# A change to a kernel

A Trainium2 kernel in Tile for eight cores. Each change is traced through the code before it is run; then its result is given, and at the end why.

## The reference

~~~python
import numpy as np
import jax
import jax.numpy as jnp
def _softmax(x, axis=-1):
    return jax.nn.softmax(x, axis=axis)
def _gelu(x):
    return jax.nn.gelu(x, approximate=True)
def _silu(x):
    return jax.nn.silu(x)
def _sigmoid(x):
    return jax.nn.sigmoid(x)
def _layernorm(x, axis=-1, eps=1e-05):
    m = jnp.mean(x, axis=axis, keepdims=True)
    v = jnp.var(x, axis=axis, keepdims=True)
    return (x - m) / jnp.sqrt(v + eps)
def _scatter_add(tgt, idx, src, axis=0):
    return tgt.at[idx].add(src)
def _segment_sum(src, seg, n):
    return jax.ops.segment_sum(src, seg, n)
kernel_name = 'mk_xattn_ffn_d1_seqx_r2_7ed6f2'
def setup_float32(seed: int=0):
    np.random.seed(seed)
    _w = jnp.asarray
    def _rec_inputs():
        import jax
        import jax.numpy as jnp
        _rk = jax.random.key(0)
        x = -0.0002928 + 1 * jax.random.normal(jax.random.fold_in(_rk, 1), (16, 224, 512), jnp.float32)
        _lenS = 224 - jax.random.randint(jax.random.fold_in(_rk, 7), (16,), 0, max(1, 224 // 4) + 1, jnp.int32)
        _lenS2 = 750 - jax.random.randint(jax.random.fold_in(_rk, 8), (16,), 0, max(1, 750 // 4) + 1, jnp.int32)
        _ctx_1024P = jax.random.normal(jax.random.fold_in(_rk, 11), (16, 16, 512), jnp.float32)
        _ctx_1024c = jax.random.dirichlet(jax.random.fold_in(_rk, 511), 0.3 * jnp.ones((16,), jnp.float32), (16, 750))
        _ctx_1024t = jnp.einsum('bsk,bkd->bsd', _ctx_1024c, _ctx_1024P)
        _ctx_1024t = _ctx_1024t * jax.lax.rsqrt(jnp.mean(jnp.square(_ctx_1024t)) + 1e-12) * 0.953939
        ctx_1024 = -1.39393e-06 + 0.999914 * (_ctx_1024t + 0.3 * jax.random.normal(jax.random.fold_in(_rk, 611), (16, 750, 512), jnp.float32))
        return (x, ctx_1024)
    x, ctx_1024 = _rec_inputs()
    def _L0_xattn_setup():
        import jax, jax.numpy as jnp
        import numpy as np
        EMBED_DIM = 512
        NUM_HEADS = 16
        HEAD_DIM = EMBED_DIM // NUM_HEADS
        key = jax.random.key(0)
        ks = jax.random.split(key, 7)
        B, S, E = (2, 1024, EMBED_DIM)
        bound = float(np.sqrt(6.0 / (E + E)))
        mkw = lambda k: jax.random.uniform(k, (E, E), jnp.float32, -bound, bound)
        return {'query': jax.random.normal(ks[0], (B, S, E), jnp.float32), 'key': jax.random.normal(ks[1], (B, S, E), jnp.float32), 'value': jax.random.normal(ks[2], (B, S, E), jnp.float32), 'Wq': mkw(ks[3]), 'Wk': mkw(ks[4]), 'Wv': mkw(ks[5]), 'Wo': mkw(ks[6])}
    _L0_xattn_all = _L0_xattn_setup()
    _L0_xattn_in = {k: v for k, v in _L0_xattn_all.items() if k in ('Wq', 'Wk', 'Wv', 'Wo')}
    del _L0_xattn_all
    def _L0_ffn_setup():
        import jax, jax.numpy as jnp
        import numpy as np
        HIDDEN = 512
        FF = 2048
        N_EXPERTS = 8
        CAP_FACTOR = 1.0
        B, S = (4, 1024)
        STD = 0.02
        def _gelu(x):
            return x * 0.5 * (1.0 + jax.lax.erf(x / 1.41421))
        key = jax.random.key(0)
        ks = jax.random.split(key, 6)
        x = jax.random.normal(ks[0], (B, S, HIDDEN), dtype=jnp.float32)
        W_sw = jax.random.normal(ks[1], (HIDDEN, N_EXPERTS), dtype=jnp.float32) * STD
        b_sw = jnp.zeros((N_EXPERTS,), dtype=jnp.float32)
        W1 = jax.random.normal(ks[2], (N_EXPERTS, HIDDEN, FF), dtype=jnp.float32) * STD
        b1 = jnp.zeros((N_EXPERTS, FF), dtype=jnp.float32)
        W2 = jax.random.normal(ks[3], (N_EXPERTS, FF, HIDDEN), dtype=jnp.float32) * STD
        b2 = jnp.zeros((N_EXPERTS, HIDDEN), dtype=jnp.float32)
        return {'x': x, 'W_sw': W_sw, 'b_sw': b_sw, 'W1': W1, 'b1': b1, 'W2': W2, 'b2': b2}
    _L0_ffn_all = _L0_ffn_setup()
    _L0_ffn_in = {k: v for k, v in _L0_ffn_all.items() if k in ('W_sw', 'b_sw', 'W1', 'b1', 'W2', 'b2')}
    del _L0_ffn_all
    return {'x': x, 'ctx_1024': ctx_1024, 'L0_xattn_Wq': _L0_xattn_in['Wq'], 'L0_xattn_Wk': _L0_xattn_in['Wk'], 'L0_xattn_Wv': _L0_xattn_in['Wv'], 'L0_xattn_Wo': _L0_xattn_in['Wo'], 'L0_ffn_W_sw': _L0_ffn_in['W_sw'], 'L0_ffn_b_sw': _L0_ffn_in['b_sw'], 'L0_ffn_W1': _L0_ffn_in['W1'], 'L0_ffn_b1': _L0_ffn_in['b1'], 'L0_ffn_W2': _L0_ffn_in['W2'], 'L0_ffn_b2': _L0_ffn_in['b2']}
def reference_float32(x, ctx_1024, L0_xattn_Wq, L0_xattn_Wk, L0_xattn_Wv, L0_xattn_Wo, L0_ffn_W_sw, L0_ffn_b_sw, L0_ffn_W1, L0_ffn_b1, L0_ffn_W2, L0_ffn_b2):
    import jax
    import jax.numpy as jnp
    def _L0_xattn_ref(query, key, value, Wq, Wk, Wv, Wo):
        import jax, jax.numpy as jnp
        import numpy as np
        EMBED_DIM = 512
        NUM_HEADS = 16
        HEAD_DIM = EMBED_DIM // NUM_HEADS
        B, L, E = query.shape
        H, D = (NUM_HEADS, HEAD_DIM)
        scale = D ** (-0.5)
        q = (query @ Wq.T).reshape(B, L, H, D) * scale
        k = (key @ Wk.T).reshape(B, -1, H, D)
        v = (value @ Wv.T).reshape(B, -1, H, D)
        scores = jax.nn.sigmoid(jnp.einsum('blhd,bshd->bhls', q, k))
        o = jnp.einsum('bhls,bshd->blhd', scores, v).reshape(B, L, E)
        return o @ Wo.T
    def _L0_ffn_ref(x, W_sw, b_sw, W1, b1, W2, b2):
        import jax, jax.numpy as jnp
        import numpy as np
        HIDDEN = 512
        FF = 2048
        N_EXPERTS = 8
        CAP_FACTOR = 1.0
        B, S = (4, 1024)
        STD = 0.02
        def _gelu(x):
            return x * 0.5 * (1.0 + jax.lax.erf(x / 1.41421))
        Bb, Ss, D = x.shape
        T = Bb * Ss
        E = W1.shape[0]
        capacity = int(CAP_FACTOR * T / E)
        xf = x.reshape(T, D)
        logits = xf @ W_sw + b_sw
        probs = jax.nn.softmax(logits, axis=-1)
        pmax = jnp.max(probs, axis=-1)
        routes = jnp.argmax(probs, axis=-1)
        factor = pmax / jax.lax.stop_gradient(pmax)
        xs = xf * factor[:, None]
        onehot = jax.nn.one_hot(routes, E, dtype=jnp.int32)
        pos = jnp.cumsum(onehot, axis=0) - 1
        pos_tok = jnp.take_along_axis(pos, routes[:, None], axis=1)[:, 0]
        keep = pos_tok < capacity
        pos_safe = jnp.where(keep, pos_tok, capacity)
        buf = jnp.zeros((E, capacity + 1, D), dtype=xs.dtype)
        buf = buf.at[routes, pos_safe].set(xs)
        buf = buf[:, :capacity]
        h = _gelu(jnp.einsum('ecd,edf->ecf', buf, W1) + b1[:, None, :])
        expert_out = jnp.einsum('ecf,efd->ecd', h, W2) + b2[:, None, :]
        gathered = expert_out[routes, jnp.minimum(pos_tok, capacity - 1)]
        final = jnp.where(keep[:, None], gathered, xs)
        return final.reshape(Bb, Ss, D)
    x = x + _L0_xattn_ref(_layernorm(x, axis=-1), ctx_1024, ctx_1024, L0_xattn_Wq, L0_xattn_Wk, L0_xattn_Wv, L0_xattn_Wo)
    x = x + _L0_ffn_ref(_layernorm(x, axis=-1), L0_ffn_W_sw, L0_ffn_b_sw, L0_ffn_W1, L0_ffn_b1, L0_ffn_W2, L0_ffn_b2)
    return x
_drawn_inputs = setup_float32
def setup_float32(seed=0):
    import zlib
    import numpy as np
    out = dict(_drawn_inputs(seed))
    spreads = {'L0_ffn_b_sw': (0.0, 0.8), 'L0_ffn_b1': (0.0, 2.0), 'L0_ffn_b2': (0.0, 2.0)}
    factors = {'L0_ffn_W_sw': 8.0, 'L0_ffn_W1': 8.0, 'L0_ffn_W2': 8.0}
    for name, (base, spread) in spreads.items():
        noise = np.random.default_rng([zlib.crc32(name.encode()), seed]).standard_normal(out[name].shape)
        drawn = base * np.exp(spread * noise) if base else spread * noise
        out[name] = jnp.asarray(drawn.astype(out[name].dtype))
    for name, factor in factors.items():
        out[name] = (out[name] * factor).astype(out[name].dtype)
    return out
def setup_inputs():
    return {k: jnp.asarray(v).astype(jnp.bfloat16) for k, v in setup_float32(0).items()}
def reference(**inputs):
    out = reference_float32(**{k: v.astype(jnp.float32) for k, v in inputs.items()})
    return jax.tree.map(lambda v: v.astype(jnp.bfloat16), out)
~~~

## The kernel

This version passes the check below.

~~~python
import concourse.bass as bass
from concourse import mybir
from concourse.replica_groups import get_cc_xor_peer_info
BF = mybir.dt.bfloat16
F32 = mybir.dt.float32
I32 = mybir.dt.int32
U32 = mybir.dt.uint32
ACT = mybir.ActivationFunctionType
ALU = mybir.AluOpType
ENG = mybir.EngineType
R8 = ("core_a", "core_b", "hbm")
D = 512
NB = 2
L = 224
ST = 6
SK = 125
TT = 4
TP = 112
NT = 32
FF = 2048
E = 8
DW = D // 2
ROW = DW + 2
BIG = 8192.0
UN = (128, 128, 128, 64)
TILES = [(u, h) for u in range(4) for h in range(UN[u] // 64)]
NQ = len(TILES)
GROUPS = [list(range(8))]
def input_shard_spec():
    return {
        "x": (R8, None, None),
        "ctx_1024": (R8, None, None),
        "L0_ffn_W1": (R8, None, None),
        "L0_ffn_b1": (R8, None),
        "L0_ffn_W2": (R8, None, None),
        "L0_ffn_b2": (R8, None),
    }
def kernel(tc, ins, outs):
    nc = tc.nc
    out = outs[0].rearrange("b l d -> (b l) d")
    x = ins["x"].rearrange("b l d -> (b l) d")
    ctx = ins["ctx_1024"].rearrange("b s d -> (b s) d")
    wd = {n: ins["L0_xattn_W" + n] for n in "kqvo"}
    wsw = ins["L0_ffn_W_sw"]
    bsw = ins["L0_ffn_b_sw"]
    w1 = ins["L0_ffn_W1"].rearrange("e d f -> (e d) f")
    b1 = ins["L0_ffn_b1"].rearrange("e f -> (e f)")
    w2 = ins["L0_ffn_W2"].rearrange("e f d -> (e f) d")
    b2 = ins["L0_ffn_b2"]
    xr = nc.dram_tensor("xr", [E, TT, TP, ROW], I32)
    with (
        tc.sbuf_pool(name="const", bufs=1) as cp,
        tc.sbuf_pool(name="work", bufs=3) as wp,
        tc.psum_pool(name="ps_big", bufs=3) as pb,
        tc.psum_pool(name="ps_small", bufs=2) as psm,
    ):
        rcnt = cp.tile([2 * E, E], BF, name="rcnt")
        ridx = cp.tile([128, E, 4], F32, name="ridx")
        idx_all = cp.tile([128, E, 4], I32, name="idx_all")
        y0_all = cp.tile([TP, E, 2, D], BF, name="y0_all")
        rows_all = [cp.tile([128, E // 2, D], BF, name="rows_all%d" % q) for q in range(NQ)]
        with (
            tc.collective(
                replica_groups=GROUPS,
                shared_outs=[xr[:, :, :, :], rcnt[:], ridx[:], idx_all[:], y0_all[:]] + [r[:] for r in rows_all],
                sems=7 + NQ,
            ) as cc,
            tc.manual_schedule(engines={ENG.PE, ENG.Activation, ENG.DVE, ENG.Pool}),
        ):
            _body(tc, nc, cc, cp, wp, pb, psm, out, x, ctx, wd, wsw, bsw, w1, b1, w2, b2, xr, rcnt, ridx, idx_all, y0_all, rows_all)
def _body(tc, nc, cc, cp, wp, pb, psm, out, x, ctx, wd, wsw, bsw, w1, b1, w2, b2, xr, rcnt, ridx, idx_all, y0_all, rows_all):
    V, S, P, G = nc.vector, nc.scalar, nc.tensor, nc.gpsimd
    pid = nc.vector.partition_id()
    pid_sp = nc.sync.partition_id()
    def to_rank0(dst, src, sem, acquire):
        for arm in tc.SwitchCoreId([ENG.Pool]):
            rank = arm.logical % 8
            masks = {r: get_cc_xor_peer_info(arm.logical - rank + r, r, node_id_4=arm.node_id_4) for r in range(8)}
            to = masks[rank]
            cc.remote_dma(dst(rank), src, remote_sem=sem, pid=to.peer_pid, routing_id=to.peer_routing_id, dma_engine_mask=to.peer_dma_mask)
            if rank == 0:
                cc.wait_inc(sem, sum(m.peer_dma_mask.bit_count() for m in masks.values()), acquire=acquire)
    early_cm = tc.sbuf_pool(name="early", bufs=1)
    ep = early_cm.__enter__()
    w_sb = {n: ep.tile([128, 4, D], BF, name="w_sb_" + n) for n in "kqv"}
    wv_ = {n: wd[n].rearrange("(m p) i -> p m i", p=128) for n in "kqvo"}
    ctx_sb = [ep.tile([SK, ST, D], BF, name="ctx_sb%d" % b, tag="ctx_sb") for b in range(1)]
    ctx_v = ctx.rearrange("(b p t) d -> p b t d", b=NB, t=ST)
    x_sb = cp.tile([TP, TT, D], BF, name="x_sb")
    x_v = x.rearrange("(j p) d -> p j d", p=TP)
    nc.sync.dma_start(out=w_sb["k"][:, 0], in_=wv_["k"][:, 0])
    nc.scalar.dma_start(out=x_sb[:, 0:2], in_=x_v[:, 0:2])
    nc.sync.dma_start(out=ctx_sb[0][:], in_=ctx_v[:, 0])
    nc.scalar.dma_start(out=w_sb["q"][:, 0], in_=wv_["q"][:, 0])
    nc.sync.dma_start(out=w_sb["v"][:], in_=wv_["v"])
    nc.sync.dma_start(out=w_sb["k"][:, 1:], in_=wv_["k"][:, 1:])
    nc.sync.dma_start(out=w_sb["q"][:, 1:], in_=wv_["q"][:, 1:])
    nc.sync.dma_start(out=x_sb[:, 2:4], in_=x_v[:, 2:4])
    wsw_sb = cp.tile([128, 4, E], BF, name="wsw_sb")
    nc.sync.dma_start(out=wsw_sb[:], in_=wsw.rearrange("(k p) e -> p k e", p=128))
    bsw_sb = cp.tile([TP, E], BF, name="bsw_sb")
    nc.sync.dma_start(out=bsw_sb[:], in_=bsw[:].partition_broadcast(TP))
    b1_sb = cp.tile([16, 128], BF, name="b1_sb")
    nc.sync.dma_start(out=b1_sb[:], in_=b1.rearrange("(t p) -> t p", p=128))
    b2_sb = cp.tile([128, D], BF, name="b2_sb")
    nc.sync.dma_start(out=b2_sb[:], in_=b2[0, :].partition_broadcast(128))
    w1_sb = cp.tile([128, 4, FF], BF, name="w1_sb")
    nc.sync.dma_start(out=w1_sb[:], in_=w1.rearrange("(k p) f -> p k f", p=128))
    w2_sb = cp.tile([128, 16, D], BF, name="w2_sb")
    nc.sync.dma_start(out=w2_sb[:], in_=w2.rearrange("(k p) d -> p k d", p=128))
    ident = cp.tile([128, 128], BF, name="ident")
    ones = cp.tile([128, 128], BF, name="ones")
    G.memset(ones[:], 1.0)
    G.affine_select(out=ident[:], in_=ones[:], pattern=[[1, 128]], compare_op=ALU.is_equal, fill=0.0, base=0, channel_multiplier=-1)
    mhalf = cp.tile([128, 1], F32, name="mhalf")
    G.memset(mhalf[:], -0.5)
    tri = cp.tile([128, 128], BF, name="tri")
    G.affine_select(out=tri[:], in_=ones[:], pattern=[[1, 128]], compare_op=ALU.is_ge, fill=0.0, base=0, channel_multiplier=-1)
    warm = cp.tile([1, 1], F32, name="warm")
    S.activation(out=warm[:], in_=mhalf[:1], func=ACT.Sigmoid)
    def late_consts():
        c = {}
        c["iota_e"] = cp.tile([TP, E], U32, name="iota_e")
        G.iota(c["iota_e"][:], pattern=[[1, E]], base=0, channel_multiplier=0)
        c["iota_s"] = cp.tile([TP, 448], BF, name="iota_s")
        G.iota(c["iota_s"][:], pattern=[[1, 448]], base=-224, channel_multiplier=0, allow_small_or_imprecise_dtypes=True)
        c["zero"] = cp.tile([128, 4 * 2 * E], BF, name="zero")
        G.memset(c["zero"][:], 0.0)
        c["row_p"] = cp.tile([TP, 1], F32, name="row_p")
        G.iota(c["row_p"][:], pattern=[[0, 1]], base=0, channel_multiplier=1, allow_small_or_imprecise_dtypes=True)
        tab = cp.tile([TP, NT], F32, name="tab")
        G.iota(tab[:], pattern=[[TP, NT]], base=TP, channel_multiplier=0, allow_small_or_imprecise_dtypes=True)
        c["row_t"] = cp.tile([TP, TT], F32, name="row_t")
        V.tensor_copy(out=c["row_t"][:], in_=tab[:, bass.ds(pid * TT, TT)])
        low = cp.tile([2 * E, E], BF, name="low")
        G.memset(low[:], 1.0)
        G.affine_select(out=low[:], in_=low[:], pattern=[[2, E]], compare_op=ALU.is_ge, fill=0.0, base=-1, channel_multiplier=-1)
        c["lower"] = cp.tile([2 * E, TP], BF, name="lower")
        V.tensor_copy(out=c["lower"][:], in_=low[:, bass.ds(pid, 1)].to_broadcast([2 * E, TP]))
        c["pick"] = cp.tile([TP, 2, 2], BF, name="pick")
        G.memset(c["pick"][:], 0.0)
        for h in range(2):
            G.memset(c["pick"][:, h, h:h + 1], 1.0)
        for g in xg:
            G.memset(g[:], 0)
        for q in range(NQ):
            G.memset(rows_all[q][:].rearrange("p r d -> p (r d)").bitcast(F32), 0.0)
        return c
    xg = [cp.tile([128, ROW], I32, name="xg%d" % u) for u in range(4)]
    wT = {n: cp.tile([128, 4, D], BF, name="wT_" + n) for n in "kqvo"}
    ctxT = ep.tile([128, 4, NB, ST, SK], BF, name="ctxT")
    xnT = cp.tile([128, 4, TT, TP], BF, name="xnT")
    kT = ep.tile([128, 4, NB, ST, SK], BF, name="kT")
    v_sb = ep.tile([SK, NB, ST, D], BF, name="v_sb")
    qT = cp.tile([128, 4, NB, L], BF, name="qT")
    oT = cp.tile([128, 4, NB, L], BF, name="oT")
    def copy_v(o, i):
        V.tensor_copy(out=o, in_=i)
    def copy_s(o, i):
        S.copy(out=o, in_=i)
    def copy_g(o, i):
        G.tensor_copy(out=o, in_=i)
    def small(shape, dt, name):
        return psm.tile(shape, dt, name=name, tag="small")
    def big(shape, dt, name):
        return pb.tile(shape, dt, name=name, tag="big")
    def transpose_w(n, m, alloc=small, cp_=copy_v):
        ps = alloc([128, 4, 128], BF, "ps_t")
        for i in range(4):
            P.transpose(ps[:, i], w_sb[n][:, m, i * 128:(i + 1) * 128], ident[:])
        cp_(wT[n][:, :, m * 128:(m + 1) * 128], ps[:])
    def transpose_ctx(b, i, alloc=small, cp_=copy_v):
        ps = alloc([128, 6, 128], BF, "ps_t")
        for t in range(ST):
            P.transpose(ps[:, t, :SK], ctx_sb[b][:, t, i * 128:(i + 1) * 128], ident[:SK, :SK])
        cp_(ctxT[:, i, b], ps[:, :, :SK])
    def ln_stats(src, n, nm):
        st = wp.tile([128, 6], F32, name="st_" + nm, tag="st", bufs=4)
        V.bn_stats(out=st[:n], in_=src)
        mv = wp.tile([128, 2], F32, name="mv_" + nm, tag="mv", bufs=4)
        V.bn_aggr(out=mv[:n], in_=st[:n])
        ve = wp.tile([128, 1], F32, name="ve_" + nm, tag="ve", bufs=4)
        V.tensor_scalar(out=ve[:n], in0=mv[:n, 1:2], scalar1=1e-5, scalar2=None, op0=ALU.add)
        rs = wp.tile([128, 1], F32, name="rs_" + nm, tag="rs", bufs=4)
        G.tensor_tensor(out=rs[:n], in0=ve[:n], in1=mhalf[:n], op=ALU.pow)
        return mv, ve, rs
    def transpose_rows(dst, src, n, alloc=small, cp_=copy_v):
        ps = alloc([128, 4, 128], BF, "ps_r")
        for i in range(4):
            P.transpose(ps[:, i, :n], src[:, i * 128:(i + 1) * 128], ident[:n, :n])
        cp_(dst, ps[:, :, :n])
    xln = {}
    def x_stats(j):
        xln[j] = ln_stats(x_sb[:, j], TP, "x")
    def x_norm(j):
        mv, _, rs = xln.pop(j)
        xn = wp.tile([TP, D], BF, name="xn", tag="row", bufs=3)
        V.tensor_scalar(out=xn[:], in0=x_sb[:, j], scalar1=mv[:TP, 0:1], scalar2=rs[:TP], op0=ALU.subtract, op1=ALU.mult)
        xln[j] = xn
    def x_t(j, alloc=small, cp_=copy_v):
        transpose_rows(xnT[:, :, j, :], xln.pop(j), TP, alloc, cp_)
    def proj_k(b, m, hf, alloc=small, cp_=copy_v):
        ps = alloc([128, 3 * SK], F32, "ps_k")
        for i in range(4):
            P.matmul(ps[:], lhsT=wT["k"][:, i, m * 128:(m + 1) * 128], rhs=ctxT[:, i, b, hf * 3:hf * 3 + 3, :], start=(i == 0), stop=(i == 3))
        cp_(kT[:, m, b, hf * 3:hf * 3 + 3, :], ps[:])
    def proj_v(b, t, alloc=small):
        ps = alloc([SK, D], F32, "ps_v")
        for i in range(4):
            P.matmul(ps[:], lhsT=ctxT[:, i, b, t, :], rhs=wT["v"][:, i, :], start=(i == 0), stop=(i == 3))
        copy_v(v_sb[:, b, t, :], ps[:])
    def proj_q(m, b, alloc=small, cp_=copy_v):
        ps = alloc([128, L], F32, "ps_q")
        for i in range(4):
            P.matmul(ps[:], lhsT=wT["q"][:, i, m * 128:(m + 1) * 128], rhs=xnT[:, i, 2 * b:2 * b + 2, :], start=(i == 0), stop=(i == 3))
        cp_(qT[:, m, b], ps[:])
    pts = {}
    def scores(g):
        b, m, tp = g // 12, (g % 12) // 3, g % 3
        scs = [big([SK, 2, 512], F32, "sc") for _ in range(2)]
        for t2 in range(2):
            for hh in range(4):
                P.matmul(
                    scs[hh // 2][:, hh % 2, t2 * L:(t2 + 1) * L],
                    lhsT=kT[hh * 32:(hh + 1) * 32, m, b, tp * 2 + t2, :],
                    rhs=qT[hh * 32:(hh + 1) * 32, m, b, :],
                    start=True, stop=True,
                )
        pts[g] = []
        for hp in range(2):
            pt = wp.tile([SK, 2, 2, L], BF, name="pt", bufs=12)
            S.activation(out=pt[:].rearrange("p a b l -> p a (b l)"), in_=scs[hp][:, :, :2 * L], func=ACT.Sigmoid, scale=32.0 ** -0.5)
            pts[g].append(pt)
    o_ps = {}
    def av(g, alloc=small):
        b, m, tp = g // 12, (g % 12) // 3, g % 3
        if tp == 0:
            o_ps[0] = alloc([128, L], F32, "o_ps")
        for t2 in range(2):
            t = tp * 2 + t2
            for hh in range(4):
                P.matmul(
                    o_ps[0][hh * 32:(hh + 1) * 32, :],
                    lhsT=v_sb[:, b, t, m * 128 + hh * 32:m * 128 + (hh + 1) * 32],
                    rhs=pts[g][hh // 2][:, hh % 2, t2, :],
                    start=(t == 0), stop=(t == ST - 1),
                )
        del pts[g]
        if tp == 2:
            copy_v(oT[:, m, b, :], o_ps[0][:])
    x1f = cp.tile([TP, 2, D], F32, name="x1f")
    xrow = cp.tile([TP, TT, ROW], I32, name="xrow")
    onehot = cp.tile([TP, TT, E], BF, name="onehot")
    y0 = cp.tile([TP, 2, D], BF, name="y0")
    csum = cp.tile([TP, E], F32, name="csum")
    K = {}
    def router_consts():
        ps = small([TP, E], F32, "ps_c")
        for i in range(4):
            P.matmul(ps[:], lhsT=ones[:, :TP], rhs=wsw_sb[:, i, :], start=(i == 0), stop=(i == 3))
        copy_v(csum[:], ps[:])
    class Half:
        def __init__(self, b):
            self.b = b
            self.x1b = [wp.tile([TP, D], BF, name="x1b", tag="row", bufs=3) for _ in range(2)]
            self.x1T = [wp.tile([128, 4, TP], BF, name="x1T", bufs=2) for _ in range(2)]
            self.mv = cp.tile([TP, 2, 2], F32, name="mv%d" % b)
            self.st = cp.tile([TP, 2, 6], F32, name="st%d" % b)
            self.x1 = [None, None]
        def wo(self, lh, ps, m0, m1):
            if m0 == 0:
                P.matmul(ps, lhsT=ident[:TP, :TP], rhs=x_sb[:, 2 * self.b + lh], start=True, stop=False)
            for m in range(m0, m1):
                P.matmul(ps, lhsT=oT[:, m, self.b, lh * TP:(lh + 1) * TP], rhs=wT["o"][:, m, :], start=False, stop=(m == 3))
        def stats(self, lh, src):
            V.bn_stats(out=self.st[:, lh], in_=src)
        def scales_a(self):
            b, mv = self.b, self.mv
            for lh in range(2):
                V.bn_aggr(out=mv[:, lh], in_=self.st[:, lh])
            self.ve = cp.tile([TP, 2], F32, name="ve%d" % b)
            V.tensor_scalar(out=self.ve[:], in0=mv[:, :, 1], scalar1=1e-5, scalar2=None, op0=ALU.add)
            self.rs = cp.tile([TP, 2], F32, name="rs%d" % b)
            G.tensor_tensor(out=self.rs[:], in0=self.ve[:], in1=mhalf[:TP, 0:1].to_broadcast([TP, 2]), op=ALU.pow)
        def scales_b(self):
            b, mv = self.b, self.mv
            meta = xrow[:, 2 * b:2 * b + 2, DW:].bitcast(F32)
            V.tensor_copy(out=meta[:, :, 1], in_=mv[:, :, 0])
            t0 = cp.tile([TP, 2, E], F32, name="t0%d" % b)
            V.tensor_tensor(out=t0[:], in0=csum[:].unsqueeze(1).to_broadcast([TP, 2, E]), in1=mv[:, :, 0:1].to_broadcast([TP, 2, E]), op=ALU.mult)
            V.tensor_tensor(out=meta[:, :, 0], in0=self.ve[:], in1=self.rs[:], op=ALU.mult)
            t1 = cp.tile([TP, 2, E], F32, name="t1%d" % b)
            V.tensor_tensor(out=t1[:], in0=bsw_sb[:].unsqueeze(1).to_broadcast([TP, 2, E]), in1=meta[:, :, 0:1].to_broadcast([TP, 2, E]), op=ALU.mult)
            self.off = cp.tile([TP, 2, E], F32, name="off%d" % b)
            V.tensor_tensor(out=self.off[:], in0=t0[:], in1=t1[:], op=ALU.subtract)
            self.nmr = cp.tile([TP, 2], F32, name="nmr%d" % b)
            V.scalar_tensor_tensor(out=self.nmr[:], in0=mv[:, :, 0], scalar=-1.0, in1=self.rs[:], op0=ALU.mult, op1=ALU.mult)
            self.rs1 = cp.tile([TP, 2], F32, name="rs1%d" % b)
            V.tensor_scalar(out=self.rs1[:], in0=self.rs[:], scalar1=1.0, scalar2=None, op0=ALU.add)
        def norm(self, lh, src, on_act, plus_x):
            dst = y0[:, lh] if plus_x else xrow[:, 2 * self.b + lh, :DW].bitcast(BF)
            scale = (self.rs1 if plus_x else self.rs)[:, lh:lh + 1]
            if on_act:
                S.activation(out=dst, in_=src, func=ACT.Identity, bias=self.nmr[:, lh:lh + 1], scale=scale)
            else:
                G.tensor_scalar(out=dst, in0=src, scalar1=scale, scalar2=self.nmr[:, lh:lh + 1], op0=ALU.mult, op1=ALU.add)
        def transposes(self, lh, alloc, cp_):
            transpose_rows(self.x1T[lh][:], self.x1b[lh], TP, alloc, cp_)
        def logits(self, alloc=small):
            lps = alloc([TP, 2, E], F32, "lps")
            for lh in range(2):
                for i in range(4):
                    P.matmul(lps[:, lh], lhsT=self.x1T[lh][:, i, :], rhs=wsw_sb[:, i, :], start=(i == 0), stop=(i == 3))
            lg = cp.tile([TP, 2, E], F32, name="lg%d" % self.b)
            V.tensor_tensor(out=lg[:], in0=lps[:], in1=self.off[:], op=ALU.subtract)
            mx = cp.tile([TP, 2, 8], F32, name="mx%d" % self.b)
            ix = cp.tile([TP, 2, 8], U32, name="ix%d" % self.b)
            for lh in range(2):
                V.max(out=mx[:, lh], in_=lg[:, lh])
            for lh in range(2):
                V.max_index(out=ix[:, lh], in_max=mx[:, lh], in_values=lg[:, lh])
            V.tensor_tensor(out=onehot[:, 2 * self.b:2 * self.b + 2], in0=K["iota_e"][:].unsqueeze(1).to_broadcast([TP, 2, E]), in1=ix[:, :, 0:1].to_broadcast([TP, 2, E]), op=ALU.is_equal)
        def send(self, lh):
            j = 2 * self.b + lh
            cc.remote_dma_broadcast_einops(xr[:, j], xrow[:, j], remote_sem=cc.sems[self.b], repeat="R p d -> S R p d")
    halves = [None, None]
    def fin0_a(lh):
        if lh == 0:
            halves[0] = Half(0)
        hf = halves[0]
        ps = small([TP, D], F32, "ps_wo")
        hf.wo(lh, ps[:], 0, 4)
        copy_v(x1f[:, lh], ps[:])
        copy_g(hf.x1b[lh][:], x1f[:, lh])
        hf.stats(lh, x1f[:, lh])
    def fin0_b():
        hf = halves[0]
        hf.scales_b()
        for lh in range(2):
            hf.norm(lh, x1f[:, lh], False, True)
        baseline(0)
        for lh in range(2):
            hf.norm(lh, x1f[:, lh], False, False)
            hf.send(lh)
    def baseline(h):
        to_rank0(lambda r: y0_all[:, r], y0[:], cc.sems[5 + NQ + h], [y0_all[:]])
        dst = out.rearrange("(c h j p) d -> h j p c d", c=E, h=NB, j=2)[h]
        for j in range(2):
            for c in (0, 4):
                nc.sync.dma_start(out=dst[j, :, c:c + 4], in_=y0_all[:, c:c + 4, j], cond=(pid_sp == 0))
    def warm_pe(n):
        ps = big([128, D], F32, "ps_warm")
        for _ in range(n):
            P.matmul(ps[:], lhsT=ones[:], rhs=ones[:].unsqueeze(1).to_broadcast([128, 4, 128]), start=True, stop=True)
    warm_pe(6)
    transpose_w("k", 0, big)
    x_stats(0)
    x_stats(1)
    x_norm(0)
    x_norm(1)
    transpose_ctx(0, 0, big, copy_s)
    transpose_ctx(0, 1, big, copy_s)
    x_t(0, big, copy_v)
    x_t(1, big, copy_v)
    transpose_ctx(0, 2, big, copy_s)
    transpose_ctx(0, 3, big, copy_v)
    transpose_w("q", 0, big)
    proj_k(0, 0, 0, big, copy_s)
    proj_q(0, 0, big)
    proj_k(0, 0, 1, big, copy_s)
    ctx_sb.append(ep.tile([SK, ST, D], BF, name="ctx_sb1", tag="ctx_sb"))
    nc.sync.dma_start(out=ctx_sb[1][:], in_=ctx_v[:, 1])
    K.update(late_consts())
    def load_wo():
        w_sb["o"] = ep.tile([128, 4, D], BF, name="w_sb_o", tag="w_sb_v")
        nc.sync.dma_start(out=w_sb["o"][:], in_=wv_["o"])
    work = []
    def add(ns, due, f, first=0):
        work.append((ns, due, first, f))
    for m in range(4):
        add(240, 99, lambda m=m: transpose_w("v", m))
    add(0, 99, load_wo)
    for j in (2, 3):
        add(0, 99, lambda j=j: x_stats(j), first=j + 1)
        add(0, 99, lambda j=j: x_norm(j), first=j + 3)
    for t in range(2):
        add(1050, 99, lambda t=t: proj_v(0, t))
    for m in range(1, 4):
        due = 3 * m - 2
        add(240, due, lambda m=m: transpose_w("k", m))
        add(240, due, lambda m=m: transpose_w("q", m))
        add(770, due, lambda m=m: proj_k(0, m, 0))
        add(460, due, lambda m=m: proj_q(m, 0))
        add(770, due, lambda m=m: proj_k(0, m, 1))
        if m == 1:
            for t in range(2, 6):
                add(1050, 4, lambda t=t: proj_v(0, t))
    for i in range(4):
        add(360, 10, lambda i=i: transpose_ctx(1, i))
    for j in (2, 3):
        add(240, 10, lambda j=j: x_t(j))
    for m in range(4):
        due = 10 + 3 * m
        add(770, due, lambda m=m: proj_k(1, m, 0))
        add(460, due, lambda m=m: proj_q(m, 1))
        add(770, due, lambda m=m: proj_k(1, m, 1))
        if m == 0:
            for mm in range(4):
                add(240, 99, lambda mm=mm: transpose_w("o", mm))
            add(60, 99, router_consts)
            for lh in range(2):
                add(1300, 12, lambda lh=lh: fin0_a(lh), first=12)
            add(0, 13, lambda: halves[0].scales_a(), first=13)
            add(0, 14, fin0_b, first=14)
            for t in range(6):
                add(1050, 14, lambda t=t: proj_v(1, t))
        if m == 1:
            for lh in range(2):
                add(240, 15, lambda lh=lh: halves[0].transposes(lh, small, copy_v), first=15)
            add(200, 16, lambda: halves[0].logits(), first=16)
    def release():
        V.memset(y0_all[:, :, :, 0:1], 0.0)
        for r in rows_all:
            V.memset(r[:, 0, 0:1], 0.0)
    add(0, 99, release, first=22)
    n_slots = 24
    todo = []
    for g in range(n_slots):
        if g == n_slots - 1:
            while todo[0] < 21:
                av(todo.pop(0))
            h1 = Half(1)
            wps = [small([TP, 512], F32, "wps") for _ in range(2)]
            for lh in range(2):
                h1.wo(lh, wps[lh][:], 0, 3)
        scores(g)
        todo.append(g)
        if g == n_slots - 1:
            break
        if g >= 5 and len(todo) > 3:
            for _ in range(3):
                av(todo.pop(0))
        left = sum(w[0] for w in work)
        budget = left / max(1, n_slots - 2 - g)
        used = 0
        while work:
            k = next((k for k, w in enumerate(work) if w[1] <= g or g == n_slots - 2), None)
            if k is None and used < budget:
                k = next((k for k, w in enumerate(work) if w[2] <= g), None)
            if k is None:
                break
            ns, due, first, f = work.pop(k)
            f()
            used += ns
    assert not work
    warm_pe(4)
    for q in todo:
        av(q, big)
    for lh in range(2):
        h1.wo(lh, wps[lh][:], 3, 4)
    S.activation(out=warm[:], in_=mhalf[:1], func=ACT.Gelu)
    early_cm.__exit__(None, None, None)
    late_cm = tc.sbuf_pool(name="late", bufs=2, reuse_waits="tile")
    lp = late_cm.__enter__()
    for lh in range(2):
        copy_s(h1.x1b[lh][:], wps[lh][:])
        h1.stats(lh, wps[lh][:])
    h1.scales_a()
    for lh in range(2):
        h1.transposes(lh, big, copy_v)
    h1.scales_b()
    h1.logits(big)
    for lh in range(2):
        h1.norm(lh, wps[lh][:], True, False)
    for lh in range(2):
        h1.norm(lh, wps[lh][:], True, True)
    cnt_ps = big([2, E], F32, "cnt_ps")
    for j in range(TT):
        P.matmul(cnt_ps[:], lhsT=K["pick"][:, j // 2, :], rhs=onehot[:, j, :], start=(j == 0), stop=(j == TT - 1))
    cnt = cp.tile([2, E], BF, name="cnt")
    copy_v(cnt[:], cnt_ps[:])
    cc.remote_dma_broadcast_einops(rcnt[:], cnt[:], remote_sem=cc.sems[2], repeat="R h e -> S (R h) e")
    h1.send(0)
    h1.send(1)
    rh = cp.tile([TP, TT, 2, E], BF, name="rh")
    V.tensor_tensor(out=rh[:, :, 0], in0=onehot[:], in1=K["row_t"][:].unsqueeze(2).to_broadcast([TP, TT, E]), op=ALU.mult)
    V.tensor_tensor(out=rh[:, :, 1], in0=onehot[:], in1=K["row_p"][:].unsqueeze(2).to_broadcast([TP, TT, E]), op=ALU.mult)
    cps = big([TP, TT, E], F32, "cps")
    P.matmul(cps[:], lhsT=tri[:TP, :TP], rhs=onehot[:], start=True, stop=False)
    for j in range(1, TT):
        P.matmul(cps[:, j:, :], lhsT=ones[:TP, :TP], rhs=onehot[:, j - 1:j, :].to_broadcast([TP, TT - j, E]), start=False, stop=False)
    cc.wait_inc(cc.sems[2], 16, acquire=[rcnt[:]])
    P.matmul(cps[:], lhsT=K["lower"][:], rhs=rcnt[:].unsqueeze(1).to_broadcast([2 * E, TT, E]), start=False, stop=True)
    ips = big([128, 4, 2, E], F32, "ips")
    P.matmul(ips[:], lhsT=ones[:], rhs=K["zero"][:], start=True, stop=False)
    u = cp.tile([TP, TT, E], F32, name="u")
    V.scalar_tensor_tensor(out=u[:], in0=cps[:], scalar=-225.0, in1=onehot[:], op0=ALU.add, op1=ALU.mult)
    pos = cp.tile([TP, TT], F32, name="pos")
    V.tensor_reduce(out=pos[:], in_=u[:], axis=mybir.AxisListType.X, op=ALU.add)
    for j in range(TT):
        oh = lp.tile([TP, 448], BF, name="oh", bufs=4)
        V.tensor_scalar(out=oh[:], in0=K["iota_s"][:], scalar1=pos[:, j:j + 1], scalar2=None, op0=ALU.is_equal)
        for u in range(4):
            P.matmul(ips[:UN[u], u], lhsT=oh[:, 128 * u:128 * u + UN[u]], rhs=rh[:, j], start=False, stop=False)
    P.matmul(ips[:], lhsT=ones[:], rhs=K["zero"][:], start=False, stop=True)
    mhi = cp.tile([128, 4, E], F32, name="mhi")
    V.tensor_copy(out=mhi[:], in_=ips[:, :, 0])
    midx = cp.tile([128, E, 4], F32, name="midx")
    V.tensor_tensor(out=midx[:].rearrange("p e q -> p q e"), in0=ips[:, :, 1], in1=mhi[:], op=ALU.add)
    warm_pe(16)
    cc.remote_dma_broadcast_einops(ridx[:], midx[:], remote_sem=cc.sems[3], rearrange="R p S q -> S p R q")
    cc.wait_inc(cc.sems[3], 16, acquire=[ridx[:]])
    ia = cp.tile([128, 4], F32, name="ia")
    V.tensor_reduce(out=ia[:], in_=ridx[:].rearrange("p r q -> p q r"), axis=mybir.AxisListType.X, op=ALU.add)
    idx = cp.tile([128, 4], I32, name="idx")
    V.tensor_scalar(out=idx[:], in0=ia[:], scalar1=-float(TP), scalar2=None, op0=ALU.add)
    cc.wait_inc(cc.sems[0], 32, acquire=[xr[:, 0:2]])
    cc.wait_inc(cc.sems[1], 32, acquire=[xr[:, 2:4]])
    xr_rows = xr.rearrange("c j p d -> (c j p) d")
    for u in range(4):
        G.indirect_dma_start(
            out=xg[u][:UN[u]], out_offset=None, in_=xr_rows,
            in_offset=bass.IndirectOffsetOnAxis(ap=idx[:UN[u], u:u + 1].bitcast(U32), axis=0),
            bounds_check=E * TT * TP - 1, oob_is_err=False,
        )
    baseline(1)
    cc.remote_dma_broadcast_einops(idx_all[:], idx[:], remote_sem=cc.sems[4], repeat="R p q -> S p R q")
    cc.wait_inc(cc.sems[4], 16, acquire=[idx_all[:]])
    pair = cp.tile([128, E // 2, 4, 2], I32, name="pair")
    for r in range(2):
        for h in range(2):
            G.tensor_copy(out=pair[64 * r:64 * r + 64, :, :, h], in_=idx_all[64 * h:64 * h + 64, r::2])
    b1T = cp.tile([128, 16], F32, name="b1T")
    b1ps = small([128, 16], BF, "b1ps")
    P.transpose(b1ps[:], b1_sb[:], ident[:16, :16])
    copy_v(b1T[:], b1ps[:])
    b1_row = lp.tile([1, FF], BF, name="b1_row", bufs=1)
    nc.sync.dma_start(out=b1_row[:], in_=b1[:].unsqueeze(0))
    hTs, x1g, gTs = {}, {}, {}
    def ffn_pre(u):
        n = UN[u]
        gT = lp.tile([128, 4, 128], BF, name="gT")
        transpose_rows(gT[:, :, :n], xg[u][:n, :DW].bitcast(BF), n)
        gTs[u] = gT
        mt = xg[u][:, DW:].bitcast(F32)
        xq = lp.tile([128, D], F32, name="xq")
        V.tensor_scalar(out=xq[:n], in0=xg[u][:n, :DW].bitcast(BF), scalar1=mt[:n, 0:1], scalar2=mt[:n, 1:2], op0=ALU.mult, op1=ALU.add)
        V.tensor_tensor(out=xq[:n], in0=xq[:n], in1=b2_sb[:n], op=ALU.add)
        x1g[u] = xq
    def ffn_in(u, part=None):
        gT = gTs[u]
        if part in (0, None):
            hTs[u] = lp.tile([128, 16, 128], BF, name="hT")
        hT = hTs[u]
        if UN[u] == 128:
            for f in range(16) if part is None else range(8 * part, 8 * part + 8):
                ps = big([128, 128], F32, "ps_h")
                for i in range(4):
                    P.matmul(ps[:], lhsT=w1_sb[:, i, f * 128:(f + 1) * 128], rhs=gT[:, i], start=(i == 0), stop=(i == 3))
                S.activation(out=hT[:, f], in_=ps[:], func=ACT.Gelu, bias=b1T[:, f:f + 1])
        else:
            n = UN[u]
            ps = big([128, 8, 64], F32, "ps_h")
            for f in range(8 * part, 8 * part + 8):
                P.matmul(ps[:, f % 8], lhsT=b1_row[:, f * 128:(f + 1) * 128], rhs=ones[:1, :n], start=True, stop=False)
                for i in range(4):
                    P.matmul(ps[:, f % 8], lhsT=w1_sb[:, i, f * 128:(f + 1) * 128], rhs=gT[:, i, :n], start=False, stop=(i == 3))
            S.activation(out=hT[:, 8 * part:8 * part + 8, :n], in_=ps[:], func=ACT.Gelu)
    def ffn_out(t):
        u, r0 = TILES[t][0], 64 * TILES[t][1]
        ps = small([128, D], F32, "ps_y")
        yq = lp.tile([64, D], BF, name="yq", bufs=4)
        for f in range(16):
            for c in range(2):
                P.matmul(ps[64 * c:64 * c + 64, :256], lhsT=hTs[u][:, f, r0:r0 + 64], rhs=w2_sb[:, f, 256 * c:256 * c + 256], start=(f == 0), stop=(f == 15))
        for c in range(2):
            V.tensor_tensor(out=yq[:, 256 * c:256 * c + 256], in0=ps[64 * c:64 * c + 64, :256], in1=x1g[u][r0:r0 + 64, 256 * c:256 * c + 256], op=ALU.add)
        to_rank0(lambda r: rows_all[t][64 * (r % 2):64 * (r % 2) + 64, r // 2], yq[:], cc.sems[5 + t], [rows_all[t][:]])
    def scatter(t):
        u, h = TILES[t]
        for i in range(E // 2):
            ins_ = G.indirect_dma_start(
                out=out, out_offset=bass.IndirectOffsetOnAxis(ap=pair[:, i, u, h:h + 1].bitcast(U32), axis=0),
                in_=rows_all[t][:, i, :], in_offset=None,
                bounds_check=E * TT * TP - 1, oob_is_err=False,
            )
            if scattered:
                tc.declare_no_dep(ins_.ins, group="scatter", reason="scattered rows are disjoint")
            tc.add_to_no_dep_group("scatter", ins_.ins)
            scattered.append(ins_)
    scattered = []
    ffn_pre(0)
    ffn_in(0)
    for t in range(NQ):
        u, h = TILES[t]
        if h == 0 and u < 3:
            ffn_pre(u + 1)
        ffn_out(t)
        scatter(t)
        if u < 3:
            ffn_in(u + 1, h)
    late_cm.__exit__(None, None, None)
~~~

## The check

Each version is built for the chip and then run in the instruction-level simulator with its race detector on. The run must end, and the outputs must be finite and agree with the reference within bounds. A version can fail by a data race, a semaphore race, a deadlock, NaN or inf, wrong values, a read of memory that it has not written, or a refusal by the build. The simulator fills memory that was never written with NaN and refuses most reads of bytes that still belong to an earlier tile. Tile gives a tile its slot at its first write; tiles of one tag take their slots in the order in which the code first writes them, while other ready work may be reordered; a deadlock over slots is found when the kernel is built.

## Change 1, to the kernel above

~~~diff
--- before.py
+++ after.py
@@ -22,9 +22,9 @@
 DW = D // 2
 ROW = DW + 2
 BIG = 8192.0
-UN = (128, 128, 128, 64)
-TILES = [(u, h) for u in range(4) for h in range(UN[u] // 64)]
-NQ = len(TILES)
+CN = (128, 128, 128, 64)
+UN = (128, 192, 128)
+NQ = 7
 GROUPS = [list(range(8))]
 def input_shard_spec():
     return {
@@ -501,7 +501,7 @@
         oh = lp.tile([TP, 448], BF, name="oh", bufs=4)
         V.tensor_scalar(out=oh[:], in0=K["iota_s"][:], scalar1=pos[:, j:j + 1], scalar2=None, op0=ALU.is_equal)
         for u in range(4):
-            P.matmul(ips[:UN[u], u], lhsT=oh[:, 128 * u:128 * u + UN[u]], rhs=rh[:, j], start=False, stop=False)
+            P.matmul(ips[:CN[u], u], lhsT=oh[:, 128 * u:128 * u + CN[u]], rhs=rh[:, j], start=False, stop=False)
     P.matmul(ips[:], lhsT=ones[:], rhs=K["zero"][:], start=False, stop=True)
     mhi = cp.tile([128, 4, E], F32, name="mhi")
     V.tensor_copy(out=mhi[:], in_=ips[:, :, 0])
@@ -519,8 +519,8 @@
     xr_rows = xr.rearrange("c j p d -> (c j p) d")
     for u in range(4):
         G.indirect_dma_start(
-            out=xg[u][:UN[u]], out_offset=None, in_=xr_rows,
-            in_offset=bass.IndirectOffsetOnAxis(ap=idx[:UN[u], u:u + 1].bitcast(U32), axis=0),
+            out=xg[u][:CN[u]], out_offset=None, in_=xr_rows,
+            in_offset=bass.IndirectOffsetOnAxis(ap=idx[:CN[u], u:u + 1].bitcast(U32), axis=0),
             bounds_check=E * TT * TP - 1, oob_is_err=False,
         )
     baseline(1)
@@ -534,53 +534,46 @@
     b1ps = small([128, 16], BF, "b1ps")
     P.transpose(b1ps[:], b1_sb[:], ident[:16, :16])
     copy_v(b1T[:], b1ps[:])
-    b1_row = lp.tile([1, FF], BF, name="b1_row", bufs=1)
-    nc.sync.dma_start(out=b1_row[:], in_=b1[:].unsqueeze(0))
-    hTs, x1g, gTs = {}, {}, {}
-    def ffn_pre(u):
-        n = UN[u]
-        gT = lp.tile([128, 4, 128], BF, name="gT")
-        transpose_rows(gT[:, :, :n], xg[u][:n, :DW].bitcast(BF), n)
-        gTs[u] = gT
-        mt = xg[u][:, DW:].bitcast(F32)
-        xq = lp.tile([128, D], F32, name="xq")
-        V.tensor_scalar(out=xq[:n], in0=xg[u][:n, :DW].bitcast(BF), scalar1=mt[:n, 0:1], scalar2=mt[:n, 1:2], op0=ALU.mult, op1=ALU.add)
+    gT = [lp.tile([128, 4, UN[u]], BF, name="gT%d" % u, bufs=1) for u in range(3)]
+    hT = [lp.tile([128, 16, UN[u]], BF, name="hT%d" % u, bufs=1) for u in range(3)]
+    x1g = {}
+    def ffn_pre(c):
+        n = CN[c]
+        ps = small([128, 4, 128], BF, "ps_r")
+        for i in range(4):
+            P.transpose(ps[:, i, :n], xg[c][:n, :DW].bitcast(BF)[:, i * 128:(i + 1) * 128], ident[:n, :n])
+        for u in range(3):
+            s0 = sum(UN[:u])
+            lo, hi = max(s0, 128 * c), min(s0 + UN[u], 128 * c + n)
+            if lo < hi:
+                copy_v(gT[u][:, :, lo - s0:hi - s0], ps[:, :, lo - 128 * c:hi - 128 * c])
+        mt = xg[c][:, DW:].bitcast(F32)
+        xq = lp.tile([128, D], F32, name="xq", bufs=3)
+        V.tensor_scalar(out=xq[:n], in0=xg[c][:n, :DW].bitcast(BF), scalar1=mt[:n, 0:1], scalar2=mt[:n, 1:2], op0=ALU.mult, op1=ALU.add)
         V.tensor_tensor(out=xq[:n], in0=xq[:n], in1=b2_sb[:n], op=ALU.add)
-        x1g[u] = xq
-    def ffn_in(u, part=None):
-        gT = gTs[u]
-        if part in (0, None):
-            hTs[u] = lp.tile([128, 16, 128], BF, name="hT")
-        hT = hTs[u]
-        if UN[u] == 128:
-            for f in range(16) if part is None else range(8 * part, 8 * part + 8):
-                ps = big([128, 128], F32, "ps_h")
-                for i in range(4):
-                    P.matmul(ps[:], lhsT=w1_sb[:, i, f * 128:(f + 1) * 128], rhs=gT[:, i], start=(i == 0), stop=(i == 3))
-                S.activation(out=hT[:, f], in_=ps[:], func=ACT.Gelu, bias=b1T[:, f:f + 1])
-        else:
-            n = UN[u]
-            ps = big([128, 8, 64], F32, "ps_h")
-            for f in range(8 * part, 8 * part + 8):
-                P.matmul(ps[:, f % 8], lhsT=b1_row[:, f * 128:(f + 1) * 128], rhs=ones[:1, :n], start=True, stop=False)
-                for i in range(4):
-                    P.matmul(ps[:, f % 8], lhsT=w1_sb[:, i, f * 128:(f + 1) * 128], rhs=gT[:, i, :n], start=False, stop=(i == 3))
-            S.activation(out=hT[:, 8 * part:8 * part + 8, :n], in_=ps[:], func=ACT.Gelu)
+        x1g[c] = xq
+    def ffn_in(u, f0, f1):
+        for f in range(f0, f1):
+            ps = big([128, UN[u]], F32, "ps_h")
+            for i in range(4):
+                P.matmul(ps[:], lhsT=w1_sb[:, i, f * 128:(f + 1) * 128], rhs=gT[u][:, i], start=(i == 0), stop=(i == 3))
+            S.activation(out=hT[u][:, f], in_=ps[:], func=ACT.Gelu, bias=b1T[:, f:f + 1])
     def ffn_out(t):
-        u, r0 = TILES[t][0], 64 * TILES[t][1]
+        u = next(u for u in range(3) if 64 * t < sum(UN[:u + 1]))
+        s0 = 64 * t - sum(UN[:u])
+        blk, r0 = t // 2, 64 * (t % 2)
         ps = small([128, D], F32, "ps_y")
         yq = lp.tile([64, D], BF, name="yq", bufs=4)
         for f in range(16):
             for c in range(2):
-                P.matmul(ps[64 * c:64 * c + 64, :256], lhsT=hTs[u][:, f, r0:r0 + 64], rhs=w2_sb[:, f, 256 * c:256 * c + 256], start=(f == 0), stop=(f == 15))
+                P.matmul(ps[64 * c:64 * c + 64, :256], lhsT=hT[u][:, f, s0:s0 + 64], rhs=w2_sb[:, f, 256 * c:256 * c + 256], start=(f == 0), stop=(f == 15))
         for c in range(2):
-            V.tensor_tensor(out=yq[:, 256 * c:256 * c + 256], in0=ps[64 * c:64 * c + 64, :256], in1=x1g[u][r0:r0 + 64, 256 * c:256 * c + 256], op=ALU.add)
+            V.tensor_tensor(out=yq[:, 256 * c:256 * c + 256], in0=ps[64 * c:64 * c + 64, :256], in1=x1g[blk][r0:r0 + 64, 256 * c:256 * c + 256], op=ALU.add)
         to_rank0(lambda r: rows_all[t][64 * (r % 2):64 * (r % 2) + 64, r // 2], yq[:], cc.sems[5 + t], [rows_all[t][:]])
     def scatter(t):
-        u, h = TILES[t]
         for i in range(E // 2):
             ins_ = G.indirect_dma_start(
-                out=out, out_offset=bass.IndirectOffsetOnAxis(ap=pair[:, i, u, h:h + 1].bitcast(U32), axis=0),
+                out=out, out_offset=bass.IndirectOffsetOnAxis(ap=pair[:, i, t // 2, t % 2:t % 2 + 1].bitcast(U32), axis=0),
                 in_=rows_all[t][:, i, :], in_offset=None,
                 bounds_check=E * TT * TP - 1, oob_is_err=False,
             )
@@ -589,14 +582,24 @@
             tc.add_to_no_dep_group("scatter", ins_.ins)
             scattered.append(ins_)
     scattered = []
-    ffn_pre(0)
-    ffn_in(0)
-    for t in range(NQ):
-        u, h = TILES[t]
-        if h == 0 and u < 3:
-            ffn_pre(u + 1)
+    def finish(t):
         ffn_out(t)
         scatter(t)
-        if u < 3:
-            ffn_in(u + 1, h)
+    ffn_pre(0)
+    ffn_in(0, 0, 16)
+    ffn_pre(1)
+    ffn_pre(2)
+    finish(0)
+    ffn_in(1, 0, 8)
+    finish(1)
+    ffn_in(1, 8, 16)
+    ffn_pre(3)
+    finish(2)
+    ffn_in(2, 0, 4)
+    finish(3)
+    ffn_in(2, 4, 10)
+    finish(4)
+    ffn_in(2, 10, 16)
+    finish(5)
+    finish(6)
     late_cm.__exit__(None, None, None)
~~~

### Trace

1. The hunks, in order.
 - Constants: `CN` takes the old chunk sizes (128,128,128,64). `UN` becomes the unit sizes (128,192,128), `TILES` goes, and `NQ = 7`.
 - Count loop: `ips` and `oh` slices use `CN`.
 - Gathers: `xg[u]` and `idx` slices use `CN`.
 - FFN set-up: `b1_row` and its load go. `gT` and `hT` become three single-slot tiles each, and `xq` gets 3 slots.
 - `ffn_pre` splits one PSUM transpose over units. `ffn_in` loses its 64-wide branch and takes an f range. Its `ps_h` is [128, UN[u]] in tag "big".
 - `ffn_out` and `scatter` derive unit, block and rows from `t`.
 - The driver is unrolled by hand.

2. Are there stale names? `TILES` was read in the old `ffn_out`, `scatter` and the driver, and all three are rewritten. `NQ` was the length of the pairs (2+2+2+1 = 7), so `sems=7 + NQ` is still 14 and `cc.sems[5 + NQ + h]` still reaches 12 and 13. `UN` remains only in the new FFN code. The counting and gathering slices keep their numbers: the last is `oh[:, 384:448]` into `ips[:64, 3]`. `u` inside the new functions is local or a comprehension variable, so the outer `u` tile and loops do not leak in.

3. Does each column of `gT` get written with the right token? By hand, with `s0` = 0, 128, 320:
 - c=0: u=0 gives lo 0, hi 128, so gT0[0:128] from ps[0:128]. For u=1, lo 128 equals hi 128, so nothing is copied.
 - c=1: u=1 gives lo 128, hi 256, so gT1[0:128].
 - c=2 (256 to 384): u=1 gives hi 320, so gT1[128:192] from ps[0:64]. u=2 gives lo 320, so gT2[0:64] from ps[64:128].
 - c=3 (384 to 448): u=2 gives gT2[64:128] from ps[0:64]. For u=1, lo 384 exceeds hi 320.

 All 448 columns are covered once. For c=3 only the first 64 columns of each `ps` block are written, and only those are read.

4. Does a consumer run ahead of its copy? `ffn_in(0, 0, 16)` follows `ffn_pre(0)`. `ffn_in(1, ...)` follows `ffn_pre(1)` and `ffn_pre(2)`, which between them fill all 192 columns. `ffn_in(2, 0, 4)` follows `ffn_pre(3)`. These are tile dependences, PE reading what DVE wrote, so Tile makes the semaphores. The f ranges are 0–8 and 8–16 for u=1, and 0–4, 4–10 and 10–16 for u=2: every f appears once.

5. `ffn_out` by hand.
 - t=0: u=0, s0=0, blk 0, r0=0. t=1: 64 < 128, so u=0, s0=64, blk 0, r0=64.
 - t=2: 128 < 320, so u=1, s0=0, blk 1. t=3: s0=64, r0=64.
 - t=4: 256 < 320, so u=1, s0=128, blk 2, r0=0; slice 128:192 is inside a width of 192.
 - t=5: 320 is not below 320, so u=2, s0=0, blk 2, r0=64. t=6: s0=64, blk 3, r0=0.

 Absolute token 64t equals 128*blk + r0 each time, so residual rows and FFN columns match. For blk 3, `xq` is written on rows 0:64, exactly those read. `hT[1]` is complete before `finish(2)` and `hT[2]` before `finish(5)`.

6. Can the three `xq` slots deadlock under the manual order? First writes are xq0, xq1, xq2 from `ffn_pre(0..2)`, then xq3 in `ffn_pre(3)`, which needs xq0's slot. The last readers of xq0 are the DVE adds of `finish(0)` and `finish(1)`, both placed before `ffn_pre(3)` on the same engine. x1g[1] and x1g[2] keep their own slots until `finish(5)`. No cycle arises. Two slots would have failed, because blk 0, 1 and 2 live together across `finish(0)`.

7. PSUM slots. "small" has two: the order is b1ps, pre0, pre1, pre2, y0, y1, pre3, y2, and so on. pre2's PE transposes wait for pre0's DVE copies, which stand earlier in DVE order. pre3 waits for y0's adds, also earlier. "big" slots are sized by the scores tile, [SK, 2, 512] F32 = 4096 B, two banks; three of them plus two one-bank smalls make 8 banks. A `ps_h` of 192 F32 is 768 B, inside one bank and under the 512-column limit the Trainium skill gives for a matmul. Each f group opens with `start=(i == 0)` in a fresh tile, so no other open group's bits in that bank are cleared.

8. Space in the late pool, which reuses the early range. Late tiles: oh 4×896 = 3584; gT 1024+1536+1024 = 3584; hT 4096+6144+4096 = 14336; xq 3×2048 = 6144; yq 4×1024 = 4096. That sums to 31744 B. The early pool held w_sb 12288, ctx_sb 6144, ctxT 12000, kT 12000 and v_sb 12288 = 54720 B. The peak therefore stays with the early pool. Distinct names with `bufs=1` give separate slots, as the live-together `xg%d` tiles use the same form.

9. Operands. The transpose input `xg[c][:n, :DW].bitcast(BF)[:, ...]` is [n,128] bf16, with `ident[:n, :n]` and a bf16 PSUM output; unit step and even length keep the 2-byte transpose's pairs aligned. DVE reads PSUM, which is allowed, and writes SBUF. The Gelu takes `ps[:]` [128,192] and `hT[1][:, f]` [128,192], with `b1T[:, f:f + 1]` as bias on 128 partitions. `b1T` is written by `copy_v(b1T[:], b1ps[:])` beforehand, and holds the same bf16 bias the removed row carried, so the last 64 rows lose no term.

10. Cross-core order. `finish(t)` runs for t = 0 to 6 on every core, sending into `rows_all[t]` with `cc.sems[5 + t]`, one semaphore per tile, and the waits stay in `to_rank0`. Nonzero ranks wait on none of these. The `yq` slot for t=4 needs t=0's send complete, which depends on no later instruction. All four gathers precede these sends on Pool, so moving `ffn_pre(2)` ahead of `finish(0)` only lengthens a DVE wait. The `scatter` index `pair[:, i, t // 2, t % 2]` equals the old (u,h), and the no-dependence group is unchanged.

11. No fault was found. The riskiest new access is xq3's reuse of xq0's slot, closed by `finish(1)` standing before `ffn_pre(3)`; next is the split copy of chunk 2, closed by the lo/hi arithmetic in step 3. A pass is the forecast, with residual doubt over allocation inside the late pool.

Verdict before the run: it passes the check (chance of passing: 91 in 100).

### Result

The version passed the check.

## Why change 1 passed

A near version gave wrong values:

~~~text
AssertionError: relative error 7.848870e-01 > 2e-2
assert 0.784886952847821 < 0.02
~~~

From that version to this one:

~~~diff
--- before.py
+++ after.py
@@ -562,5 +562,5 @@
         u = next(u for u in range(3) if 64 * t < sum(UN[:u + 1]))
         s0 = 64 * t - sum(UN[:u])
-        c, r0 = t // 2, 64 * (t % 2)
+        blk, r0 = t // 2, 64 * (t % 2)
         ps = small([128, D], F32, "ps_y")
         yq = lp.tile([64, D], BF, name="yq", bufs=4)
@@ -569,5 +569,5 @@
                 P.matmul(ps[64 * c:64 * c + 64, :256], lhsT=hT[u][:, f, s0:s0 + 64], rhs=w2_sb[:, f, 256 * c:256 * c + 256], start=(f == 0), stop=(f == 15))
         for c in range(2):
-            V.tensor_tensor(out=yq[:, 256 * c:256 * c + 256], in0=ps[64 * c:64 * c + 64, :256], in1=x1g[c][r0:r0 + 64, 256 * c:256 * c + 256], op=ALU.add)
+            V.tensor_tensor(out=yq[:, 256 * c:256 * c + 256], in0=ps[64 * c:64 * c + 64, :256], in1=x1g[blk][r0:r0 + 64, 256 * c:256 * c + 256], op=ALU.add)
         to_rank0(lambda r: rows_all[t][64 * (r % 2):64 * (r % 2) + 64, r // 2], yq[:], cc.sems[5 + t], [rows_all[t][:]])
     def scatter(t):
~~~

The easiest place to go wrong is the residual in `ffn_out`. A 64-row tile now takes its hidden columns by unit but its residual by 128-row chunk, and the function also has two `for c in range(2)` loops over output halves. The version holds because the chunk has its own name: `blk, r0 = t // 2, 64 * (t % 2)`, read as `x1g[blk][r0:r0 + 64, ...]`. For t = 4 that is x1g[2], rows 0 to 63, while the product uses `hT[1]` columns 128 to 191: token 256 in both.

The near version wrote `c, r0 = t // 2, 64 * (t % 2)` and read `x1g[c]`. The loops rebind `c`, so columns 0 to 255 always took x1g[0] and columns 256 to 511 always x1g[1]. Tiles 0 and 1 were then half right, tiles 2 and 3 half right, and tiles 4 to 6 wholly wrong: finite residuals of other tokens, which fits "relative error 7.848870e-01 > 2e-2". The rule is Python's: a loop target rebinds a local name. It comes from the code.

The near version also read x1g[0] after `ffn_pre(3)` asks for a fourth `xq` in three slots. Its message shows wrong values only. The likely reason that no slot fault came first is that nothing there reads x1g[2], since the rebound `c` is only 0 or 1, so that tile's slot is free for the fourth once its own writes are done.

On a chip. No chip run of this version is shown, and a pass in the simulator leaves that open.

The trace in hindsight. The forecast was right. Step 5 decided it: it ran t = 0 to 6 and matched block and row with the hidden columns, which is what `blk` secures, though it never remarked on the `c` loops beside it. Three statements are inexact, none of which touches the verdict. Step 6 keeps x1g[1] until `finish(5)`, but its last read is in `finish(3)`. Step 10 says that the waits stay in `to_rank0` and that nonzero ranks wait on none of these. `cc.wait_inc` there only declares the count, and the reads of `rows_all[t]` in `scatter`, after the arms join, wait for the largest count over the arms on every rank; the join pads the nonzero ranks up to it, so nothing hangs. Step 10 also says that the earlier `ffn_pre(2)` only lengthens a DVE wait, but its PE transposes read `xg[2]` and wait for the gather too. The recounted figures agree: 14 semaphores, 448 columns, 31744 B against 54720 B. The pass settles the doubt over allocation in the late pool, in the simulator. Step 6's "Two slots would have failed" was not run.

To carry over. When a rewrite adds an index to a function that already has loops, check that no loop target rebinds it before its last use, and recompute each tile's operand rows for every trip.
